# A change to a kernel

A Trainium2 kernel in Tile. Each change is traced through the code before it is run; then its result is given, and at the end why.

## The inputs

From the reference program:

~~~python
kernel_name = 'mk_conv_preact_d4_conv_nhwc128_35ac63'
~~~

The reference program's inputs, by name, type and shape:

~~~text
x: float32 [4, 56, 56, 128]
L0_conv_wq: float32 [128, 128]
L0_conv_bq: float32 [128]
L0_conv_wk: float32 [128, 128]
L0_conv_bk: float32 [128]
L0_conv_wv: float32 [128, 128]
L0_conv_bv: float32 [128]
L0_conv_wo: float32 [128, 128]
L0_conv_bo: float32 [128]
L0_conv_w1: float32 [128, 512]
L0_conv_b1: float32 [512]
L0_conv_w2: float32 [512, 128]
L0_conv_b2: float32 [128]
L0_conv_g1: float32 [128]
L0_conv_be1: float32 [128]
L0_conv_g2: float32 [128]
L0_conv_be2: float32 [128]
L1_conv_We: float32 [128, 256]
L1_conv_be: float32 [128]
L1_conv_Wn: float32 [128, 256]
L1_conv_bn: float32 [128]
L2_conv_wK: float32 [2, 1, 32, 16, 16, 2]
L2_conv_wKs: float32 [32, 1]
L2_conv_bKs: float32 [32]
L2_conv_wQ: float32 [2, 1, 32, 16, 16, 2]
L2_conv_wQs: float32 [32, 1]
L2_conv_bQs: float32 [32]
L2_conv_wV: float32 [2, 1, 32, 16, 16, 2]
L2_conv_wVs: float32 [32, 1]
L2_conv_bVs: float32 [32]
L2_conv_wP: float32 [2, 32, 1, 32, 32, 2]
L2_conv_wPs: float32 [1, 32]
L2_conv_bPs: float32 [1]
L2_conv_wM0: float32 [2, 1, 1, 32, 32, 2]
L2_conv_wM0s: float32 [1, 1]
L2_conv_bM0s: float32 [1]
L2_conv_wM1: float32 [2, 1, 1, 32, 32, 2]
L2_conv_wM1s: float32 [1, 1]
L2_conv_bM1s: float32 [1]
L2_conv_norm_g: float32 [6]
L2_conv_norm_b: float32 [6]
L3_conv_W: float32 [128, 128, 3, 1]
L3_conv_b: float32 [128]
~~~

## The kernel

This version passes the check below. Parts that the changes do not touch are left out, as marked.

~~~python
import functools
import math
from contextlib import ExitStack
import numpy as np
import concourse.bacc as bacc
import concourse.bass as bass
import concourse.tile as tile
from concourse import mybir
from concourse.bass_utils import run_bass_kernel_spmd
F32 = mybir.dt.float32
AF = mybir.ActivationFunctionType
ALU = mybir.AluOpType
AX = mybir.AxisListType
PSUM = bass.MemoryType.PSUM
DRAM = bass.MemoryType.DRAM
P = 128
B = 4
HH = 56
# ... lines 19 to 59 left out
def pack(arrays):
    rest, parts, places = {}, {}, {}
    for n, a in arrays.items():
        p = pack_of(n)
        if p is None:
            rest[n] = a
            continue
        flat = a.reshape(len(a), -1)
        c = sum(f.shape[1] for f in parts.setdefault(p, []))
        parts[p].append(np.pad(flat, ((0, P - len(a)), (0, 0))))
        places.setdefault(p, []).append((n, a.shape, c))
    return {**rest, **{"pack_" + p: np.concatenate(f, 1) for p, f in parts.items()}}, places
# ... lines 72 to 151 left out
def layer_norm(k, pool, psum, src, dst, g, be):
    nc = k.nc
    for j0 in range(0, NBLK, 4):
# ... lines 155 to 167 left out
        for q, j in enumerate(js):
# ... lines 169 to 171 left out
            nc.scalar.activation(dst[:, blk(j)], dst[:, blk(j)], AF.Identity, bias=be)
def evac(k, i, out, ps, bias):
    if i % 2:
        k.nc.scalar.activation(out, ps, AF.Identity, bias=bias)
# ... lines 176 to 182 left out
def window_attention(k, w, xw, xf):
    nc, tc = k.nc, k.tc
    scale = 1.0 / math.sqrt(32.0)
    with ExitStack() as es:
        big = es.enter_context(tc.tile_pool(name="w_big", bufs=1))
        wk = es.enter_context(tc.tile_pool(name="w_wk", bufs=2))
# ... lines 189 to 209 left out
        for p0 in range(0, NPAIR, 4):
# ... lines 211 to 222 left out
            nc.vector.tensor_reduce(red, smf, AX.X, ALU.max)
            nc.gpsimd.tensor_sub(smf, smf, bc(red, 2, T2))
            nc.scalar.activation(smf, smf, AF.Exp, scale=scale)
            den = wk.tile([T2, 16], F32, tag="den", name="w_den")
            nc.vector.tensor_reduce(den, smf, AX.X, ALU.add)
# ... lines 228 to 248 left out
def fast_windows(k, w, xw, xf, mr, shift, beside, Q, K, V, h1, inverse):
    nc, tc = k.nc, k.tc
    scale = 1.0 / math.sqrt(32.0)
    heads = [slice(32 * h, 32 * h + 32) for h in range(4)]
    halves = [slice(0, 64), slice(64, P)]
    N = 8 * WIN
# ... lines 255 to 258 left out
    with ExitStack() as es:
        big = es.enter_context(tc.tile_pool(name="w_big", bufs=1))
        wk = es.enter_context(tc.tile_pool(name="w_wk", bufs=2))
# ... lines 262 to 283 left out
        turns = 0
        def bank():
            nonlocal turns
            if source:
                return source[0]()
            turns += late
            if turns % 2:
# ... lines 291 to 294 left out
        def norm(g):
            out, x = fixed[g % BUFS][0][:, :N], xw[:, g * N:(g + 1) * N]
            if g < 2:
                nc.scalar.activation(out, x, AF.Identity, bias=shift, scale=mr[:, 1:2])
            else:
                apply_norm(k, out, x, mr)
        def project(g):
# ... lines 302 to 311 left out
            nc.scalar.activation(kT[:, :N], pk[:, :N], AF.Identity, bias=w.bk)
# ... lines 313 to 315 left out
        def score(g):
# ... lines 317 to 324 left out
            nc.scalar.activation(pT[:, :16 * WIN].rearrange("p (a n) -> p a n", a=2), ss[:, :, :8 * WIN], AF.Exp,
                                 scale=scale, bias=k.wkeys)
# ... lines 327 to 369 left out
        def root(i):
            nc.scalar.activation(inverse[:, i, :], roots[i][:, :N], AF.Sqrt, scale=1024.0, bias=eps)
# ... lines 372 to 380 left out
        def attended(g):
            nonlocal chunk
            b = group(g)
            for dst, wt, bias in ((Q, w.fq, w.fbq), (K, w.fk, w.fbk)):
                pm = bank()
                nc.tensor.matmul(pm[:, :N], wt, h1[:, b], start=True, stop=True)
                nc.scalar.activation(dst[:, b], pm[:, :N], AF.Identity, bias=bias)
# ... lines 388 to 399 left out
        def step(root):
            nonlocal root_next
            if begun and (root or not root_next):
                root_next = next(steps, None) == "root"
# ... lines 404 to 424 left out
        while not root_next and next(steps, "end") not in ("root", "end"):
# ... lines 426 to 430 left out
        for _ in steps:
            pass
    rest = [((attended, 2),), ((divide, 3),)] + [((attended, g), (divide, g + 1)) for g in range(3, 7)]
    rest.append(((attended, 7),))
    def finish(n):
        for stage, g in rest[n]:
            stage(g)
    def use(banks):
        source.append(banks)
        return finish, len(rest)
    return use
def global_attention(k, w, xf):
    nc, tc = k.nc, k.tc
    scale = 1.0 / math.sqrt(32.0)
    with ExitStack() as es:
        big = es.enter_context(tc.tile_pool(name="a_big", bufs=1))
        wk = es.enter_context(tc.tile_pool(name="a_wk", bufs=3))
# ... lines 448 to 474 left out
        for p in range(2):
            rows = slice(0, 97)
            for c in range(NKC):
                cs = slice(c * KC, (c + 1) * KC)
                for j in range(NBLK):
                    for i in range(2):
                        pm = psum.tile([P, 512], F32, tag="mm", name="a_p1")
                        nc.tensor.matmul(pm[:KC, :NB], qa[rows, p, i, cs], ka[rows, p, blk(j)], start=True, stop=True)
                        nc.vector.tensor_reduce(mx7[:, c, i, j:j + 1], pm[:KC, :NB], AX.X, ALU.max)
            mx = wk.tile([KC, NKC, 2], F32, name="a_mx")
            nc.vector.tensor_reduce(mx, mx7, AX.X, ALU.max)
# ... lines 486 to 493 left out
            for j in range(NBLK):
                po = psum.tile([P, 512], F32, tag="acc", name="a_po")
                for c in range(NKC):
# ... lines 497 to 501 left out
                    nc.scalar.activation(pT, ss[:, :, :NB], AF.Exp, scale=scale)
# ... lines 503 to 506 left out
                for i in range(2):
# ... lines 508 to 511 left out
                    nc.scalar.activation(oT[o, blk(j)], oT[o, blk(j)], AF.Identity, bias=w.bv[o])
# ... lines 513 to 523 left out
def fast_layer(k, w, xw, xf, x1, st, beside, mr, shift):
    nc, tc = k.nc, k.tc
    scale = 1.0 / math.sqrt(32.0)
    heads = [slice(32 * h, 32 * h + 32) for h in range(4)]
    half = (slice(0, 64), slice(64, 128))
    with ExitStack() as es:
# ... lines 530 to 537 left out
        wk = es.enter_context(tc.tile_pool(name="f_wk", bufs=2))
# ... lines 539 to 542 left out
        blocks = [Env() for _ in range(NBLK)]
        queue, ready = [], []
# ... lines 545 to 584 left out
        def values(room):
            while ready and room > 0:
                j, c, part = ready.pop(0)
                if room == 1 and part == WHOLE:
                    part = slice(0, NB // 2)
                    ready.insert(0, (j, c, slice(NB // 2, NB)))
# ... lines 591 to 593 left out
        def remainder(j):
# ... lines 595 to 599 left out
            nc.scalar.activation(blocks[j].p24, ss[:, 0:2, :NB], AF.Exp, scale=scale)
        def finish(j, left=None):
# ... lines 602 to 616 left out
            def rest():
# ... lines 618 to 621 left out
            if j == NBLK - 1:
                return rest
            rest()
# ... lines 625 to 631 left out
        def deviation(i0, m, n):
# ... lines 633 to 636 left out
            nc.scalar.activation(r, pm[:32 * m, n, :NB], AF.Sqrt, scale=1024.0, bias=eps[:32 * m])
# ... lines 638 to 645 left out
        N = 8 * WIN
        parts = [slice(wi * N, (wi + 1) * N) for wi in range(8)]
        made = {}
        def hidden(wi):
            hT = made[wi] = ring[:, 4 * (wi % 2):4 * (wi % 2) + 4, :N]
            for f in range(4):
                nc.tensor.matmul(pm[:, f, :N], w.f1[:, f * P:(f + 1) * P], oT[:, parts[wi]], start=True, stop=True)
# ... lines 653 to 661 left out
        def result(wi):
            ts, hT = parts[wi], made.pop(wi)
# ... lines 664 to 682 left out
        with tc.manual_schedule(engines={mybir.EngineType.PE, mybir.EngineType.Activation, mybir.EngineType.DVE}):
            t, special, n_bank = 0, 0, 0
            def scores(n):
# ... lines 686 to 694 left out
                nc.scalar.activation(ring[:, slot:slot + m, :], ss[:, :m, :NB], AF.Exp, scale=scale)
# ... lines 696 to 704 left out
            for n in range(n_rest):
# ... lines 706 to 708 left out
                ready.extend(queue)
                queue.clear()
            turn = 0
            while t < 96 * NBLK:
                scores(0)
                scores(1)
                room = ROOM[turn % 4] + (len(ready) > 3)
# ... lines 716 to 721 left out
                ready.extend(queue)
                queue.clear()
                if special < NBLK and t >= 96 * special + 7 and (not special or hasattr(blocks[special - 1], "raw")):
# ... lines 725 to 730 left out
                    if not j:
                        ready.append((0, 24, WHOLE))
                    else:
                        started = hasattr(blocks[j], "po")
                        finish(j - 1, j if started else None)
                        if not started:
                            ready.append((j, 24, WHOLE))
# ... lines 738 to 740 left out
            while ready:
# ... lines 742 to 781 left out
        for i, (n, bias) in enumerate((("bvo", w.bo), ("fbq", w.bq), ("fbk", w.bk), ("fbv", w.bv))):
# ... lines 783 to 792 left out
def norm_steps(k, x, b, wk, psum):
# ... lines 794 to 814 left out
    for o in (slice(0, 4 * NB), slice(4 * NB, TOK)):
        nc.scalar.activation(sq[:, o], x[:, o], AF.Square, bias=t[:, 0:1], scale=mr[:, 1:2])
    k.squares[b] = sq
    yield
def input_norms(k, x, pool, wk, psum, weights):
# ... lines 820 to 834 left out
    def longest(b):
        for n in range(NBLK * b // 4, (NBLK * b + NBLK) // 4):
            nc.vector.tensor_reduce(tops[:, n:n + 1], banks.pop(n)[:, :NB], AX.X, ALU.max)
    ps = psum.tile([1, 2, 2, 2, P], F32, tag="z_p", name="z_p", bufs=1)
    def fill(n):
        for _ in range(n):
# ... lines 841 to 843 left out
    work = weights(ps)
    for _ in range(NBLK + 1):
        next(steps[0])
    for b in range(1, B):
        for n in range(NBLK + 1):
            next(steps[b])
            if n in (1, 4):
                next(steps[b - 1])
# ... lines 852 to 854 left out
            if n == 5 and b == 3:
                next(work)
# ... lines 857 to 860 left out
    next(steps[3])
    products(2)
    longest(2)
    next(steps[3])
    next(work)
    next(work)
# ... lines 867 to 869 left out
    nc.vector.tensor_reduce(top, tops, AX.X, ALU.max)
# ... lines 871 to 873 left out
    next(work)
    nc.vector.tensor_reduce(k.longest, pt[0:1, :P], AX.X, ALU.max)
    fill(4)
def score_bounds(k, w, bounds, wk, ps, limits=(76.0, 64.0)):
# ... lines 878 to 890 left out
        for i, (wt, bias) in enumerate(((w.wq, w.bq), (w.wk, w.bk))):
# ... lines 892 to 904 left out
    for layer in range(2):
        norm = wk.tile([1, 2, 2, 4], F32, name="z_norm%d" % layer, bufs=1)
        both, limit = bounds[layer]
        nc.vector.tensor_reduce(norm, both.rearrange("p i a (h d) -> p i a h d", h=4), AX.X, ALU.add)
        bounds[layer] = norm, limit
    yield
def scores_are_small(k, bounds, pool, wk):
# ... lines 912 to 921 left out
    nc.vector.tensor_reduce(top, most.rearrange("p a h -> p (a h)"), AX.X, ALU.max)
# ... lines 923 to 925 left out
def mlp(k, w, xf, xw, x1, st):
    nc, tc = k.nc, k.tc
    N = 8 * WIN
    with ExitStack() as es:
        big = es.enter_context(tc.tile_pool(name="m_big", bufs=1))
        wk = es.enter_context(tc.tile_pool(name="m_wk", bufs=2))
        psum = es.enter_context(tc.tile_pool(name="m_ps", bufs=2, space=PSUM))
        y = big.tile([P, TOK], F32, name="m_y")
        parts = [slice(wi * N, (wi + 1) * N) for wi in range(8)]
        def hidden(ts):
            hT = wk.tile([P, 4, N], F32, name="m_hT")
            for f in range(4):
                ph = psum.tile([P, 512], F32, tag="mm", name="m_ph", bufs=4)
                nc.tensor.matmul(ph[:, :N], w.f1[:, f * P:(f + 1) * P], y[:, ts], start=True, stop=True)
                nc.scalar.activation(hT[:, f, :], ph[:, :N], AF.Gelu, bias=w.fb1[:, f:f + 1])
            return hT
        es.enter_context(tc.manual_schedule(engines={mybir.EngineType.PE, mybir.EngineType.Activation,
                                                     mybir.EngineType.DVE}))
        squares, roots = {}, {}
        root = wk.tile([P, 1], F32, name="m_root")
        nc.scalar.activation(root, k.eps, AF.Sqrt)
        def central(wi):
            pc = psum.tile([P, 512], F32, tag="mm", name="m_pc", bufs=4)
            yb = y[:, parts[wi]]
            nc.tensor.matmul(pc[:, :N], k.centre, xf[:, parts[wi]], start=True, stop=True)
            squares[wi] = wk.tile([P, N], F32, name="m_sq", bufs=3)
            if wi < 4:
                nc.scalar.activation(squares[wi], pc[:, :N], AF.Square)
                nc.vector.tensor_copy(yb, pc[:, :N])
            else:
                nc.scalar.copy(yb, pc[:, :N])
                nc.gpsimd.tensor_mul(squares[wi], yb, yb)
        def deviation(wi):
            pv = psum.tile([P, 512], F32, tag="v", name="m_pv")
            nc.tensor.matmul(pv[:, :N], k.ones_c, squares.pop(wi), start=True, stop=True)
            roots[wi] = wk.tile([P, N], F32, name="m_r", bufs=8)
            nc.scalar.activation(roots[wi], pv[:, :N], AF.Sqrt, bias=k.eps)
        def divide(wi):
            if wi < 8:
                r = roots.pop(wi)
                nc.vector.reciprocal(r, r)
                nc.vector.tensor_mul(y[:, parts[wi]], y[:, parts[wi]], r)
        for n in range(10):
            if n < 8:
                central(n)
            if 1 <= n < 5:
                deviation(n - 1)
            elif n > 5:
                deviation(n - 2)
            if n == 3:
                divide(0)
        divide(1)
        divide(2)
        def image_rows(wi, i0, i1):
            r0 = (7 * wi + 3 + i0) % HH
            return x1[:, r0:r0 + i1 - i0, :]
        def statistics(wi):
            for i0, i1 in (((0, 7),) if wi < 7 else ((0, 4), (4, 7))):
                nc.vector.bn_stats(st[:, wi + (i0 > 0), :], image_rows(wi, i0, i1).rearrange("p l n -> p (l n)"))
        def windows(t):
            return t.rearrange("p (w i j) -> p w i j", w=8, i=7)
        ahead = hidden(parts[0])
        for wi, ts in enumerate(parts):
            hT = ahead
            if wi < 7:
                ahead = hidden(parts[wi + 1])
            else:
                nc.scalar.activation(root, k.eps, AF.Sqrt)
            po = psum.tile([P, 512], F32, tag="acc", name="m_po")
            for f in range(4):
                nc.tensor.matmul(po[:, :N], w.w2[:, f, :], hT[:, f, :], start=(f == 0), stop=(f == 3))
            divide(wi + 3)
            if wi < 7:
                nc.vector.scalar_tensor_tensor(xf[:, ts], po[:, :N], w.b2, xf[:, ts], ALU.add, ALU.add)
                if wi:
                    statistics(wi - 1)
                add, a, x = nc.gpsimd.tensor_add, windows(xf[:, ts]), windows(xw[:, ts])
            else:
                nc.vector.scalar_tensor_tensor(xf[:, ts], xf[:, ts], w.b2, xw[:, ts], ALU.add, ALU.add)
                statistics(6)
                add, a, x = nc.vector.tensor_add, windows(xf[:, ts]), windows(po[:, :N])
            for i0, i1 in (((0, 7),) if wi < 7 else ((0, 4), (4, 7))):
                rows = image_rows(wi, i0, i1)
                add(rows[:, :, 3:52].rearrange("p i (w j) -> p w i j", w=7), a[:, 0:7, i0:i1, :], x[:, 0:7, i0:i1, :])
# ... lines 1010 to 1016 stand in the diff
    M = HH // 4
    quarters = [slice(32 * q, 32 * q + 32) for q in range(4)]
    with ExitStack() as es:
        big = es.enter_context(tc.tile_pool(name="e_big", bufs=1))
        wk = es.enter_context(tc.tile_pool(name="e_wk", bufs=2))
        psum = es.enter_context(tc.tile_pool(name="e_ps", bufs=1, space=PSUM))
        def bank():
            return psum.tile([P, 512], F32, tag="mm", name="e_mm")
        xg = big.tile([P, TOK], F32, name="e_xg")
        shift = wk.tile([P, 1], F32, name="e_shift", bufs=1)
        ready = {}
        def normed(j):
            if j < 2:
                apply_norm(k, xg[:, blk(j)], xf[:, blk(j)], mr)
            elif j < NBLK:
                nc.scalar.activation(xg[:, blk(j)], xf[:, blk(j)], AF.Identity, bias=shift, scale=mr[:, 1:2])
        def project(j):
            if j >= NBLK:
                return
            pa = [psum.tile([P, 512], F32, name="e_pa", bufs=4) for r in range(4)]
            pc = psum.tile([P, 512], F32, tag="e_pc", name="e_pc", bufs=2)
            def first(r):
                nc.tensor.matmul(pa[r][:, :NB], w.W1[:, r, :], xg[:, blk(j)], start=True, stop=True)
            first(0)
            xm = xg[:, blk(j)].rearrange("p (l m) -> p l m", l=8)
            for r, o in enumerate(quarters):
                for q in range(4):
                    nc.tensor.matmul(pc[quarters[q], 8 * M * r:8 * M * (r + 1)].rearrange("p (l m) -> p l m", l=8),
                                     w.nW2[:, o], xm[:, :, M * q:M * (q + 1)], start=True, stop=True)
            for r in range(1, 4):
                first(r)
            c = wk.tile([P, 4, 8, M], F32, name="e_c")
            a = wk.tile([P, 4, NB], F32, name="e_a")
            ready[j] = pc, pa, c, a
        def evacuate(j, part):
            if j >= NBLK:
                return
            pc, pa, c, a = ready[j]
            for r in range(2 * part, 2 * part + 2):
                nc.scalar.activation(a[:, r, :], pa[r][:, :NB], AF.Identity, bias=w.be[:, r:r + 1])
                if r == 0:
                    nc.scalar.copy(c.rearrange("p r l m -> p (r l m)"), pc[:, :NB])
            if part == 1:
                nc.scalar.activation(xf[:, blk(j)], xf[:, blk(j)], AF.Identity, bias=w.bn)
        def terms(j, m, t, r0, r1, e):
            pc, _, c, a = ready[j]
            if e == "d":
                c = pc[:, :NB].rearrange("p (r l m) -> p r l m", r=4, l=8)
            cm = bc(c[:, r0:r1, :, m], 3, HH)
            am = a[:, r0:r1, :].rearrange("p r (l n) -> p r l n", l=8)
            if e == "d":
                nc.vector.tensor_tensor(t, am, cm, ALU.max)
            else:
# ... lines 1070 to 1075 stand in the diff
        def begun(j):
            po = psum.tile([P, 512], F32, tag="mm", name="e_po")
            nc.tensor.matmul(po[:, :NB], w.Wn[:, 0, :], xg[:, blk(j)], start=True, stop=False)
            return po
        def output(j, sums, po=None):
            if po is None:
                po = begun(j)
            nc.tensor.matmul(po[:, :NB], w.Wn[:, 1, :], sums, start=False, stop=True)
            return po
        def finish(j, po):
            nc.vector.scalar_tensor_tensor(xf[:, blk(j)], po[:, :NB], w.nbn, xf[:, blk(j)], ALU.max, ALU.add)
        with tc.manual_schedule(engines={mybir.EngineType.PE, mybir.EngineType.Activation, mybir.EngineType.DVE}):
            idle = psum.tile([P, 512], F32, tag="e_pc", name="e_idle", bufs=2)
            def fill(n):
                for _ in range(n):
                    nc.tensor.matmul(idle[:, :3 * P], k.ident, bc(k.ones, 1, 3), start=True, stop=True)
            mr = group_norm_factors(k, wk, bank, st, fill)
            nc.vector.tensor_scalar(shift, mr[:, 0:1], mr[:, 1:2], -1.0, ALU.mult, ALU.mult)
            for j in range(2):
                normed(j)
            project(0)
            for part in range(2):
                evacuate(0, part)
            project(1)
            last = po = None
# ... lines 1101 to 1113 stand in the diff
                             [g for g, e in enumerate(turns) if e == "d"][:3] + [turns.index("p")]}
                    for r in range(4):
                        for g, t in early.items():
                            terms(j, ms[g], t[:, r:r + 1], r, r + 1, turns[g])
                for g, e in enumerate(turns):
# ... lines 1119 to 1131 stand in the diff
                                             start=(g == 0), stop=(g == len(turns) - 1))
                    if g == 3 and po is not None:
                        finish(j - 2, po)
                    if g == 5:
                        evacuate(j + 1, 0)
                    if g == 7:
                        evacuate(j + 1, 1)
                    if g == 10:
                        normed(j + 2)
                    if g == 6 and end:
                        po = output(*last)
                    if g == 9 and end:
                        finish(j - 1, po)
                    if g == 11:
                        for r in range(4):
                            nc.tensor.matmul(acc[quarters[r], :NB].rearrange("p (l n) -> p l n", l=8), w.S[:, 1, :],
                                             bc(rest[:, r, :], 2, HH), start=False, stop=False)
# ... lines 1149 to 1157 stand in the diff
                    idle = psum.tile([P, 512], F32, tag="e_pc", name="e_idle", bufs=2)
                    fill(2)
                if last and not end:
                    po = output(*last)
                project(j + 2)
                last = j, sums
            po = output(*last, po)
            fill(2)
            finish(NBLK - 1, po)
def edge_weights(k, w, pool):
    for n, t in (("nW2", w.W2), ("nbn", w.bn)):
        r = pool.tile(list(t.shape), F32, name="e_" + n)
        k.nc.vector.tensor_scalar_mul(r, t, -1.0)
        setattr(w, n, r)
def l1_host(i):
    We, Wn = i["L1_conv_We"], i["L1_conv_Wn"]
    W1 = np.broadcast_to(We[:, :P].T.reshape(P, 4, 1, 32), (P, 4, 4, 32)).reshape(P, 4, P)
    S = np.tile(np.eye(32, dtype=np.float32), (4, 1))
    return {
        "w1_W1": W1, "w1_W2": We[:, P:].T, "w1_be": np.tile(i["L1_conv_be"].reshape(4, 32).T, (4, 1)),
        "w1_Wn": Wn.T.reshape(2, P, P).transpose(1, 0, 2), "w1_bn": i["L1_conv_bn"].reshape(P, 1),
        "w1_S": np.stack((S, -S), 1),
    }
NPIX = 56 * 128
ND = 28 * 64
RS = np.r_[0:14, 40:56]
RR = np.r_[0:14, 42:56]
C_BLOCKS_S = ((0, 1, 0), (1, 9, 1), (9, 16, 1))
C_BLOCKS_R = ((16, 24, 0), (24, 32, 0), (32, 33, 1))
ORDER = np.array([[16 * (i // 8) + 8 * half + i % 8 for i in range(h2, 16, 2) for half in range(2)] for h2 in range(2)])
def l2_constants():
    f = np.float32
    c = {}
    w, col, h = np.arange(128), np.arange(33), np.arange(56)
    a = 2 * np.pi * np.outer(w, col) / 128
    c["fw"] = np.stack([np.cos(a), -np.sin(a)], 1)
    def fh(freqs, scale):
        t = 2 * np.pi * np.outer(h, freqs) / 56
        x = [np.concatenate([np.cos(t), -np.sin(t)], 1), np.concatenate([np.sin(t), np.cos(t)], 1)]
        n = len(freqs)
        ix = [np.concatenate([-m[:, n:], m[:, :n]], 1) for m in x]
        return np.stack([np.stack(x, 1), np.stack(ix, 1)], 1) * scale
    def pad(m):
        return np.concatenate([m, np.zeros(m.shape[:-1] + (64 - m.shape[-1],))], -1)
    s = math.sqrt(ND) / NPIX
    r = np.arange(28)
    neg = np.zeros((28, 28))
    neg[r, -r % 28] = 1
    sym = np.zeros((64, 64))
    sym[:28, :28] = (np.eye(28) + neg) / 2
    sym[28:56, 28:56] = (np.eye(28) - neg) / 2
    def stacked(m):
        o = np.zeros((2, 64) + m.shape[2:])
        o[:, :56] = np.moveaxis(m, 1, 0)
        return o.reshape((P,) + m.shape[2:])
    c["fs"] = np.stack([stacked(pad(fh(RS, v)).transpose(0, 2, 1, 3).reshape(56, 2, P))
                        for v in (s, s * math.sqrt(2))], 1)
    fr = [stacked(pad(fh(RR, v))[:, 0]) for v in (s * math.sqrt(2), s)]
    c["fr"] = np.stack([fr[0], fr[1] @ sym], 1)
    v = fh(np.arange(56), 1.0 / NPIX)
    c["fx"] = stacked(v[:, 0])
    c["fv"] = np.concatenate([v, np.zeros((8,) + v.shape[1:]), v, np.zeros((8,) + v.shape[1:])])
    t = 2 * np.pi * np.outer(np.arange(56), h) / 56
    c["gh"] = np.stack([np.concatenate([np.cos(t), -np.sin(t)]), np.concatenate([np.sin(t), np.cos(t)])], 1)
    a = 2 * np.pi * np.outer(np.arange(32), w) / 128
    ck = np.where(np.arange(32) == 0, 1.0, 2.0)[:, None]
    c["gw"] = np.concatenate([np.stack([ck * np.cos(a), -ck * np.sin(a)], 1)] * 4)
    c["gv"] = np.concatenate([np.stack([ck ** 0.5 * np.cos(a), -ck ** 0.5 * np.sin(a)], 1)] * 4)
    m = np.zeros((2, 64, 4))
    for ri in range(2):
        for n, r in enumerate(RS):
            m[:, 30 * ri + n] = (2 * (0 < r < 14), r not in (40, 41), 0 < r < 14, 0.5)
            if r == 42:
                m[:, 30 * ri + n] = (ri == 0, 1, 1, 1)
    c["qm"] = m.reshape(P, 4)
    m = np.zeros((2, 4, 16, 5))
    for ri in range(2):
        for n, r in enumerate((12, 13, 40, 41)):
            m[ri, n, :] = (r < 14, 0, r >= 40, 1, 2 * ri - 1)
            m[ri, n, 0, 0] *= 2
# ... lines 1238 to 1240 left out
def l2_host(i):
# ... lines 1242 to 1265 left out
    at = [list(RS).index(r) for r in (12, 13, 40, 41)]
    other = at[2:] + at[:2]
    apart = np.zeros((2, 4, 16, 2, 2, 2, HEADS), f)
    for x, rows in enumerate((at, other)):
# ... lines 1270 to 1306 left out
    w["ms"] = every(np.concatenate([g[n].ravel() for n in ("wM0s", "bM0s", "wM1s", "bM1s")]))
    return {"w2_" + n: v for n, v in w.items()}
def normed_images(k, w, st, b, wk, bank, xp, xad, xat):
    nc = k.nc
    def tiny(name):
        return wk.tile([P, HH], F32, name="s_" + name, bufs=1)
# ... lines 1313 to 1347 left out
    nc.scalar.activation(t1, var, AF.Sqrt, bias=k.eps)
# ... lines 1349 to 1371 left out
    def normed():
        for t in range(0, HH, 14):
            if b == B - 1:
                nc.scalar.activation(x[:, t:t + 14, :], x[:, t:t + 14, :], AF.Identity, bias=t1, scale=mr[:, 1:2])
# ... lines 1376 to 1385 left out
    nc.scalar.activation(d, d, AF.Sqrt, bias=k.eps)
# ... lines 1387 to 1395 left out
    wk, psum = pools
# ... lines 1397 to 1410 left out
    wk, psum = pools
# ... lines 1412 to 1441 left out
def spectra(k, w, st, xat, images, bulk):
# ... lines 1443 to 1446 left out
    with ExitStack() as es:
        wk = es.enter_context(tc.tile_pool(name="s_wk", bufs=2))
# ... lines 1449 to 1457 left out
        def fill(n):
            for _ in range(n):
                nc.tensor.matmul(idle[:, :3 * P], k.ident, bc(k.ones, 1, 3), start=True, stop=True)
        def go_on(n):
            for _ in range(n):
                next(norm, None)
        for n in range(4):
            next(first[0])
# ... lines 1466 to 1469 left out
        for b in range(B):
            for n, _ in enumerate(sample_spectra(k, st, b, (wk, psum), zs.pop(b))):
                go_on(4 if b == 0 and n < 7 else 2 if b and n > 8 else 1)
                if b < B - 1 and n in (2, 5, 7, 9):
                    next(first[b + 1])
# ... lines 1475 to 1500 left out
def score_weights(nc, pool, qk, qkr, qks, m, out):
    for x in range(2):
# ... lines 1503 to 1510 left out
        if qk.shape[3] > 1:
            s = pool.tile([P, HEADS], F32, tag="s", name="q_skip")
            nc.gpsimd.tensor_scalar_mul(s, qks[:, x], m[:, 1:2])
            rest = qk[:, x, 0, 1:, :]
            nc.gpsimd.tensor_add(rest, rest, bc(s, 1, rest.shape[1]))
# ... lines 1516 to 1529 left out
def attention_weights(k, I, w, st):
    nc, tc = k.nc, k.tc
    g, g4 = st.g, st.g4
    with ExitStack() as es:
        big = es.enter_context(tc.tile_pool(name="q_big", bufs=1))
        wk = es.enter_context(tc.tile_pool(name="q_wk", bufs=2))
        psum = es.enter_context(tc.tile_pool(name="q_ps", bufs=2, space=PSUM))
        T = big.tile([P, B, 64], F32, name="q_T")
# ... lines 1538 to 1547 left out
        at = st.AT.rearrange("p (i f) b t -> p b i f t", f=2)
# ... lines 1549 to 1561 left out
        def make(bp, c, n, b2):
# ... lines 1563 to 1571 left out
            elif n:
# ... lines 1573 to 1603 left out
        def softmax(bp, bank, less, scale, ends=((0, 1),)):
            red, den = {}, {}
            for i in range(2):
                red[i] = st.atp.tile([P, 16], F32, tag="red", name="q_red", bufs=2)
                nc.vector.tensor_reduce(red[i], sc[:, 2 * bp + i], AX.X, ALU.max)
                less(sc[:, 2 * bp + i], sc[:, 2 * bp + i], bc(red[i], 2, HH))
                nc.scalar.activation(sc[:, 2 * bp + i], sc[:, 2 * bp + i], AF.Exp, scale=1.0 / math.sqrt(ND))
                yield
            for end in ends:
                for i in end:
                    den[i] = st.atp.tile([P, 16], F32, tag="den", name="q_den", bufs=2)
                    nc.vector.tensor_reduce(den[i], sc[:, 2 * bp + i], AX.X, ALU.add)
                    nc.vector.reciprocal(den[i], den[i])
                    scale(sc[:, 2 * bp + i], sc[:, 2 * bp + i], bc(den[i], 2, HH))
                    yield
                for i in end:
                    b = 2 * bp + i
                    for i0 in range(0, 8, 4):
# ... lines 1622 to 1626 left out
                        nc.scalar.copy(at[:, b, i0:i0 + 4], pt[:112].rearrange("p i (f t) -> p i f t", f=2))
# ... lines 1628 to 1631 left out
        for _ in range(4):
# ... lines 1633 to 1635 left out
        for n, item in enumerate(seq):
# ... lines 1637 to 1647 left out
            if n >= 3 and between and (item[0] == 0 or n % 4 == 2 and n > 38) and next(between[0], 0) == 0:
                between.pop(0)
        for steps in between:
            for _ in steps:
                pass
    return functools.partial(softmax, 1)
def attend(k, I, w, st, dd, xat, xm, softmax, beside, psum):
    nc, tc = k.nc, k.tc
    with ExitStack() as es:
        mk = es.enter_context(tc.tile_pool(name="x_wk", bufs=1))
        wk = es.enter_context(tc.tile_pool(name="u_wk", bufs=2))
# ... lines 1659 to 1665 left out
        turns = [(g, n, bp) for g in range(4) for n in (1, 2, 0) for bp in range(2)]
        ds, ready, taken = {}, {}, [0]
        def prepare(turn):
            if turn == len(turns):
                return
            g, n, bp = turns[turn]
# ... lines 1672 to 1691 left out
            ready[turn] = x, px
# ... lines 1693 to 1703 left out
        def fill(n):
            for _ in range(n):
# ... lines 1706 to 1708 left out
        for turn, (g, n, bp) in enumerate(turns):
            cs = slice(8 * g, 8 * g + 8)
            x, px = ready.pop(turn)
            po = psum.tile([P, 512], F32, tag="b", name="u_po")
            left = 16
            for i in range(2):
                for h0, m, e in (shares if turn else first)[left < 16]:
# ... lines 1716 to 1729 left out
                    for step in steps.get((turn, left), ()):
                        next(step)
# ... lines 1732 to 1735 left out
                if left == 8:
                    prepare(turn + 1)
                    if turn > 2:
                        next(mixing, None)
                    if turn > 3:
                        next(beside, None)
# ... lines 1742 to 1745 left out
            elif n == 2:
                nc.scalar.activation(re, pc, AF.Copy, scale=-1.0)
            else:
                late = [(re, re, pc), (im, im, pc)]
        for add in late:
            nc.vector.tensor_add(*add)
def mix_images(k, I, w, st, wk, bank, xat, xm):
    nc = k.nc
    halves = (slice(0, HH), slice(64, 64 + HH))
    parts = [(bp, w0) for bp in range(2) for w0 in range(0, P, 16)]
    loaded = {}
    def load(u):
        if u < len(parts):
            bp, w0 = parts[u]
# ... lines 1760 to 1805 left out
    for u, (bp, w0) in enumerate(parts):
# ... lines 1807 to 1820 left out
CONV_WEIGHTS = ("M0", "M0rev", "M1", "M1rev", "ms", "nb")
def conv_weights(k, w, pool):
    nc = k.nc
    def times(out, x, f):
        nc.scalar.activation(out, x, AF.Identity, scale=f)
    def plus(out, x, y):
        nc.scalar.activation(out, x, AF.Identity, bias=y)
# ... lines 1828 to 1836 left out
    for m, rev in ((w.M0, w.M0rev), (w.M1, w.M1rev)):
        plus(m[:, 0, 0:1], m[:, 0, 0:1], rev[:, 0:1])
        nc.scalar.activation(m[:, 1, 0:1], rev[:, 1:2], AF.Identity, bias=m[:, 1, 0:1], scale=-1.0)
# ... lines 1840 to 1843 left out
    times(w.bg, w.nb[:, 2:3], w.ms[:, 0:1])
    plus(w.bg, w.bg, w.nb[:, 3:4])
    plus(w.bg, w.bg, w.ms[:, 1:2])
    yield
    plus(w.bo, w.nb[:, 1:2], w.nb[:, 5:6])
    times(w.nms, w.ms[:, 2:3], -1.0)
    times(w.g12, w.ng[:, 1:2], w.ng[:, 2:3])
    times(w.g12m, w.g12, w.ms[:, 0:1])
# ... lines 1852 to 1865 left out
    def add(self, engine, cost, run, after=(), takes=(), gives=(), lag=0.0, table=None):
        op = Env()
        op.engine, op.cost, op.run, op.after, op.lag, op.table = engine, cost, run, list(after), lag, table
# ... lines 1869 to 1897 left out
def half_sample(k, w, st, plan, b, half, whole, pools, rows, x2d, xm):
    nc = k.nc
    wk, bank, banks = pools.wk, pools.bank, pools.banks
    T, G = HH // 2, HH // 8
# ... lines 1902 to 1904 left out
    count = [0]
    def buf(n):
        count[0] += 1
        return n, me + (count[0],)
    def tile_of(shape, tag):
        return wk.tile(shape, F32, tag=tag, name="o_" + tag, bufs=plan.buffers.get(tag, 6))
    def slots(x, i):
        return x.rearrange("p (g s) h -> p s g h", s=4)[:, 2 * i:2 * i + 2]
    def op(engine, cost, after=(), takes=(), gives=(), **kw):
        return lambda run: plan.add(engine, cost, run, after, takes, gives, **kw)
    def padded(name, t, after):
        @op("POOL", 0.4, after, [t])
        def clear():
            V[name] = x = tile_of([P, T, 64], "t")
            nc.gpsimd.memset(x[:, :, HH:], 0.0)
        return clear
    def over_h(y, name, after, d, v):
        @op("PE", 2.2, after, [d, v])
        def run():
            V[name] = pv = banks()
            V.v = tile_of([P, G, 112], "v")
# ... lines 1926 to 1944 left out
    def over_w(src, after, gives=()):
        d, z = buf("d"), buf("z")
        @op("PE", 3.2, after, [d, z])
        def run():
            V.w = ps = banks()
            V.z = tile_of([P, T // 2, 2, 32], "z")
# ... lines 1951 to 1958 left out
    def weighted(m, after, z, y, dc=None):
        muls, t = [], [buf("t0"), buf("t1")]
        prev = after
        for x in range(2):
            d = buf("d")
            def product(x=x):
                V["p%d" % x] = pd = banks()
                V["t%d" % x] = tile_of([112, T, 32], "t%d" % x)
# ... lines 1967 to 1972 left out
            def mul(x=x):
# ... lines 1974 to 1976 left out
                if dc is not None and x == 0:
                    V[dc] = tile_of([1, T], "dc")
# ... lines 1979 to 1981 left out
        def total():
            V.y = tile_of([112, T, 32], "y")
# ... lines 1984 to 1988 left out
    def sums(name, lhsT, src, n, after, gives):
# ... lines 1990 to 1997 left out
        def reduce():
            V[name] = tile_of([P, G], name)
            nc.vector.tensor_reduce(V[name], L.ps[:, :G * n].rearrange("p (g x) -> p g x", g=G), AX.X, ALU.add)
# ... lines 2001 to 2009 left out
    def everywhere(src, n, after, outs):
# ... lines 2011 to 2018 left out
        def copies():
            ps = L.ps[:, :4 * n * G].rearrange("p (s x g) -> p s x g", s=4, x=n)
            for i, (name, gain) in enumerate(outs):
                V[name] = tile_of([P, T], name)
# ... lines 2023 to 2030 left out
    def squares(src, after, sq):
        ops = []
        for i in range(2):
            def run(i=i):
                if i == 0:
                    V.sq = tile_of([P, T, HH], "sq")
# ... lines 2037 to 2042 left out
    def load_a():
        V.a = tile_of([P, T, HH], "a")
# ... lines 2045 to 2059 left out
        def add(i=i):
# ... lines 2061 to 2064 left out
    def squares_of_att(i):
        if i == 0:
            V.sq = tile_of([P, T, HH], "sq")
# ... lines 2068 to 2076 left out
    def roots():
        V.r = tile_of([P, 2, G], "r")
        nc.scalar.activation(V.r[:, 0], V.s1, AF.Sqrt, bias=k.eps)
        nc.scalar.activation(V.r[:, 1], V.s1, AF.Sqrt, bias=w.eps2, scale=w.c1)
    @op("DVE", 0.4, [roots])
    def inverses():
        nc.vector.reciprocal(V.r, V.r)
        V.e = tile_of([P, G], "e")
# ... lines 2085 to 2110 left out
    if not half:
        @op("SP", 0.5, [var] + rows.before_x, [("x", b)], lag=6.0)
        def load_x():
            whole.x = pools.x().tile([P, HH + 2, HH], F32, tag="x", name="o_x")
            whole.gs, whole.nl, whole.na = (tile_of(s, n) for s, n in (([P, 8, 6], "gs"), ([P, HH], "nl"),
# ... lines 2116 to 2125 left out
    def constant():
        nc.scalar.activation(xh(), xh(), AF.Identity, bias=w.bo)
# ... lines 2128 to 2144 left out
    def spread_copy():
        V.dcs = tile_of([P, G], "dcs")
# ... lines 2147 to 2157 left out
    for i in range(2):
        def add3(i=i):
            for u in range(2):
                nc.vector.scalar_tensor_tensor(slots(V.a, i)[:, u], slots(V.g[:, :, :HH], i)[:, u], w.ms[:, 2:3],
# ... lines 2162 to 2185 left out
    def sums_a():
        nc.vector.tensor_reduce(whole.nl[:, t0:t0 + T], xh(), AX.X, ALU.add)
    @op("DVE", 3.0, whole.done[-2:])
    def sums_l():
        nc.vector.tensor_reduce(whole.na[:, half], xh().rearrange("p l a -> p a l"), AX.X, ALU.add)
    whole.sums = (whole.sums if half else []) + [sums_a, sums_l]
def last_layer(k, w, plan, b, whole, pools, out):
    nc = k.nc
    wk, bank, banks = pools.wk, pools.bank, pools.banks
    V = Env()
    count = [0]
    def buf(n):
        count[0] += 1
        return n, (b, count[0])
    def tile_of(shape, tag):
        return wk.tile(shape, F32, tag=tag, name="o_" + tag, bufs=plan.buffers.get(tag, 2))
    def op(engine, cost, after=(), takes=(), gives=(), **kw):
# ... lines 2203 to 2207 left out
    def aggregate():
        V.mv = tile_of([P, 2], "mv")
# ... lines 2210 to 2215 left out
    def deviations():
        f = tile_of([P, 8], "lf")
# ... lines 2218 to 2229 left out
    def scale():
        nc.vector.reciprocal(V.r, V.r)
        V.wr = tile_of([P, 3, P], "wr")
# ... lines 2233 to 2241 left out
    @op("DVE", 1.2, [scale, over_l], (), [b3])
    def offsets():
# ... lines 2244 to 2247 left out
        V.nl = tile_of([P, HH + 2], "nlp")
# ... lines 2249 to 2251 left out
        V.na = tile_of([P, 3, HH], "nap")
# ... lines 2253 to 2263 left out
    def rows():
        V.s12 = tile_of([P, 2, HH], "s12")
# ... lines 2266 to 2268 left out
    for i, (j, n) in enumerate(pieces):
        d, o = buf("d"), buf("o")
        def spread(i=i, j=j, n=n):
            V["o%d" % i] = x = tile_of([P, 16, HH], "o")[:, :n]
            nc.gpsimd.tensor_add(x, bc(V.s12[:, 0, j:j + n], 2, HH), bc(V.s12[:, 1, :], 1, n))
        def convolve(i=i, j=j, n=n):
            V["d%d" % i] = pd = banks()
            for u in range(n // 8):
                for t in range(3):
                    at = (j + 8 * u + t) * HH
                    nc.tensor.matmul(pd[:, u, :NB], V.wr[:, t, :], flat()[:, at:at + NB], start=(t == 0), stop=(t == 2))
        def add(i=i, n=n):
            o2 = V["o%d" % i].rearrange("p (u l) a -> p u (l a)", l=8)
            nc.vector.tensor_add(o2, o2, V["d%d" % i][:, :n // 8, :NB])
        def relu(i=i):
            nc.scalar.activation(V["o%d" % i], V["o%d" % i], AF.Relu)
# ... lines 2285 to 2289 left out
        p2 = plan.add("PE", 0.3 * n, convolve, [scale] + whole.done, [d])
# ... lines 2291 to 2294 left out
def attended_rows(k, st, plan, bp, pools):
    nc = k.nc
    T = HH // 2
# ... lines 2298 to 2301 left out
    for c0 in range(0, 32, 8):
# ... lines 2303 to 2314 left out
        for b, half in units:
            def copy_rows(b=b, half=half, c0=c0, L=L, dve=dve):
                o = rows.y[b, half][:, :, c0:c0 + 8].rearrange("p t c -> p c t")
                at = 64 * (b % 2) + T * half
                (nc.vector.tensor_copy if dve else nc.scalar.copy)(o, L.pt[:112, :, at:at + T])
# ... lines 2320 to 2353 left out
def outputs(k, w, st, ys, x2d, xm, out, psum):
    tc = k.tc
    with ExitStack() as es:
        pools = Env()
        pools.wk = es.enter_context(tc.tile_pool(name="o_wk", bufs=2))
        opened, taken = [], [0]
        def filled(t, out):
            for _ in range(plan.idle):
# ... lines 2362 to 2385 left out
        wholes = [Env() for _ in range(B)]
# ... lines 2387 to 2417 left out
def build(k, packs, I, out):
    nc, tc = k.nc, k.tc
    with ExitStack() as es:
# ... lines 2421 to 2438 left out
        with tc.tile_pool(name="w01", bufs=1) as wp, tc.tile_pool(name="io", bufs=1) as io:
            with ExitStack() as pre:
                xs = pre.enter_context(tc.tile_pool(name="i_x", bufs=B - 1))
                x = [xw] + [xs.tile([P, TOK], F32, name="i_x") for _ in range(B - 1)]
# ... lines 2443 to 2457 left out
                def weights(ps):
                    steps = score_bounds(k, w0, bounds, wk, ps)
                    next(steps)
                    added = attention_bias(k, w0, wp)
                    yield
                    next(steps)
# ... lines 2464 to 2494 left out
            with small.Else():
# ... lines 2496 to 2499 left out
                with tc.tile_pool(name="n_x", bufs=2) as xs, tc.tile_pool(name="n_ps", bufs=2, space=PSUM) as psum:
                    for b in range(B - 1):
                        xp = xs.tile([P, HH, HH], F32, name="n_x")
                        nc.sync.dma_start(xp, x2d[b])
                        for _ in normed_images(k, w2, st, b, io, lambda: psum.tile([P, 512], F32, name="n_ps"), xp,
# ... lines 2505 to 2522 left out
        with tc.tile_pool(name="xh", bufs=1) as xp:
# ... lines 2524 to 2549 left out
        w2.slot = es.enter_context(tc.tile_pool(name="slot", bufs=1)).tile([P, 4, P], F32, name="slot")
# ... lines 2551 to 2570 left out
~~~

## The check

Each version is built for the chip and then run in the instruction-level simulator with its race detector on. The run must end, and the outputs must be finite and agree with the reference within bounds. A version can fail by a data race, a semaphore race, a deadlock, NaN or inf, wrong values, a read of memory that it has not written, or a refusal by the build. The simulator fills memory that was never written with NaN and refuses most reads of bytes that still belong to an earlier tile. Tile gives a tile its slot at its first write; tiles of one tag take their slots in the order in which the code first writes them, while other ready work may be reordered; a deadlock over slots is found when the kernel is built. The race detector takes semaphore waits and drains, with what follows from them, as order. Queue order serves between TensorE's matmuls and transposes, except in the row-tile case below; on another engine it does not order a compute instruction's write after an earlier compute instruction's read, whatever the distance. It also counts as data races, when nothing orders them, two engines on one PSUM bank and 32-partition quadrant, reads included; two matmuls from different row tiles of one tiling mode into one bank and quadrant; and two Pool instructions in which different Q7 cores both read or both write the same 16 partitions, the cores being counted from each operand's start partition. A wait on an engine's compute instruction covers its earlier compute instructions. Most reads of SBUF or PSUM bytes last written under another tensor's name are refused, padding included.

## Change 1, to the kernel above

~~~diff
--- before.py
+++ after.py
@@ -1010,7 +1010,7 @@
                 add(rows[:, :, 52:56], a[:, 7, i0:i1, 0:4], x[:, 7, i0:i1, 0:4])
                 add(rows[:, :, 0:3], a[:, 7, i0:i1, 4:7], x[:, 7, i0:i1, 4:7])
         statistics(7)
-EDGE_TURNS, EDGE_END = "ddpddpsdpdpddp", "ddpddpdpdpdddd"
+EDGE_TURNS, EDGE_END = "ddpddpdpdpsddp", "ddpddpdpdphddd"
 def edge_layer(k, w, x1, st):
     nc, tc = k.nc, k.tc
     xf = x1.rearrange("p l n -> p (l n)")
@@ -1070,6 +1070,17 @@
                 nc.gpsimd.tensor_sub(t, am, cm)
                 tf = t.rearrange("p r l n -> p (r l n)")
                 nc.scalar.activation(tf, tf, AF.Relu)
+        def singles(j, m):
+            t = tile_of("a", 2)
+            yield t
+            _, _, c, a = ready[j]
+            less = wk.tile([P, 2, 8], F32, name="e_less")
+            nc.scalar.activation(less, c[:, 0:2, :, m], AF.Identity, scale=-1.0)
+            for r in range(2):
+                for l in range(8):
+                    nc.scalar.activation(t[:, r, l, :], a[:, r, HH * l:HH * (l + 1)], AF.Relu, bias=less[:, r, l:l + 1])
+                    if l % 4 == 3:
+                        yield
         def tile_of(e, n=4):
             return wk.tile([P, n, 8, HH], F32, tag="e_%s%d" % (e, n), name="e_t" + e,
                            bufs=2 if n < 4 else 7 if e == "d" else 4)
@@ -1101,13 +1112,15 @@
             for j in range(NBLK):
                 end = j == NBLK - 1
                 turns = EDGE_END if end else EDGE_TURNS
-                nd, ns = turns.count("d"), turns.count("s")
+                nd, ns, nh = turns.count("d"), turns.count("s"), turns.count("h")
                 acc = psum.tile([P, 512], F32, name="e_acc")
                 rest = wk.tile([P, 4, 8], F32, name="e_rest")
-                at, ms = {"d": 0, "p": nd + ns, "s": nd}, []
+                at, ms = {"d": 0, "p": nd + ns + nh, "s": nd, "h": nd}, []
                 for e in turns:
                     ms.append(at[e])
                     at[e] += 1
+                work = singles(j, nd)
+                single = next(work)
                 early = {}
                 if j == 0:
                     early = {g: tile_of(turns[g]) for g in
@@ -1119,13 +1132,15 @@
                     m = ms[g]
                     if g in early:
                         parts = [(early[g], 0)]
-                    elif e == "s":
-                        parts = [(tile_of("d", 2), 0), (tile_of("p", 2), 2)]
-                        for t, r in parts:
-                            terms(j, m, t, r, r + 2, "p" if r else "d")
+                    elif e in "sh":
+                        e = "p" if e == "s" else "d"
+                        parts = [(single, 0), (tile_of(e, 2), 2)]
+                        terms(j, m, parts[1][0], 2, 4, e)
                     else:
                         parts = [(tile_of(e), 0)]
                         terms(j, m, parts[0][0], 0, 4, e)
+                    if g in (2, 4, 6, 8):
+                        next(work)
                     for t, r0 in parts:
                         for r in range(t.shape[1]):
                             nc.tensor.matmul(acc[quarters[r0 + r], :NB], w.S[:, 0, :], t[:, r].rearrange("p l n -> p (l n)"),
@@ -1149,9 +1164,11 @@
                         if end:
                             po = begun(j)
                     if g == 8:
-                        if ns:
-                            nc.vector.tensor_reduce(rest[:, 0:2], ready[j][2][:, 0:2, :, 0:nd + 1], AX.X, ALU.add)
-                        nc.vector.tensor_reduce(rest[:, 2 if ns else 0:4], ready[j][2][:, 2 if ns else 0:4, :, 0:nd], AX.X, ALU.add)
+                        if nh:
+                            nc.vector.tensor_reduce(rest[:, 0:2], ready[j][2][:, 0:2, :, 0:nd], AX.X, ALU.add)
+                            nc.vector.tensor_reduce(rest[:, 2:4], ready[j][2][:, 2:4, :, 0:nd + 1], AX.X, ALU.add)
+                        else:
+                            nc.vector.tensor_reduce(rest, ready[j][2][:, :, :, 0:nd], AX.X, ALU.add)
                 sums = wk.tile([P, NB], F32, name="e_sums")
                 nc.scalar.copy(sums, acc[:, :NB])
                 if end:
~~~

### Trace

Step 1. The diff, hunk by hunk.
- Constants: new `EDGE_TURNS` and `EDGE_END` strings; the `s` turn moves from g=6 to g=10, and an `h` appears at g=10 of the end string.
- `singles(j, m)`: a generator on ScalarE. New tile tag `e_a2` (2 bufs, [P,2,8,56]), new tile `e_less` [P,2,8], reads of `c` and `a`.
- Loop head: `nh`, the m indices per letter, `work` and `single = next(work)`.
- Turn body: the split turn takes quarters 0-1 from `single` and 2-3 from a `p` or `d` two-quarter tile; `next(work)` at g 2, 4, 6, 8.
- `rest`: the DVE correction sums change their index ranges.

Step 2. Constants. `M = HH // 4` is 14, so each string must cover m = 0..13 once. "ddpddpdpdpsddp" has d at 0,1,3,4,6,8,11,12 (8), p at 2,5,7,9,13 (5), s at 10. "ddpddpdpdphddd" has d at 0,1,3,4,6,8,11,12,13 (9), p at 2,5,7,9 (4), h at 10. Both total 14. With `at`, the normal block gives d 0..7, s 8, p 9..13; the end block gives d 0..8, h 9, p 10..13. Every m occurs exactly once.

Step 3. Is the algebra still right? A `d` term is max(a, c), and c comes from `w.nW2`, the negated weight, so relu(a − c) = max(a, c) − c. The −c is supplied by `rest` through `w.S[:, 1, :]`, which holds −S. A `p` term is relu(a − c) and wants no correction.
- Normal block: quarters 0-1 at m=8 come from `singles`, Relu(a + less) with less = −c, hence no correction. Quarters 2-3 take `e = "p"`, hence no correction. The sum over `0:nd` = 0:8 for all quarters matches.
- End block: quarters 0-1 at m=9 come from `singles`, so `0:nd` = 0:9. Quarters 2-3 take `e = "d"`, so they need m=9 as well, and `0:nd + 1` = 0:10 gives it.
Both sets of corrections agree with the terms.

Step 4. Is `single` fully written before the matmuls at g=10? The opening `next(work)` runs to `yield t`. The call at g=2 writes `less`, then r=0 l=0..3, and yields at l=3. The call at g=4 writes r=0 l=4..7; g=6 writes r=1 l=0..3; g=8 writes r=1 l=4..7 and yields. That is four yields for four calls, so no StopIteration arises, and all 16 runs of 56 elements fill the 2x8x56 tile. The first read is at g=10, `parts = [(single, 0), ...]`. No NaN bytes remain.

Step 5. Are the sources of `singles` ready? For j=0, `evacuate(0, part)` runs for both parts before the loop, writing `a` for r=0..3 and `c` through `nc.scalar.copy`. For j=3, `evacuate(3, 0)` and `evacuate(3, 1)` run at g=5 and g=7 of block 2. For j=6 they run in block 5. `ready[j]` is filled by `project`, which precedes each. The generator unpacks `ready[j]` only at g=2, after these. The source is the SBUF `c`, so no new PSUM access appears on ScalarE.

Step 6. Same-engine hazard: `less` is written by one ACTIVATE and read as bias by the next. Queue order alone would not make that safe, but these are tile accesses inside the Tile context, which tracks the read-after-write and emits the wait; `manual_schedule` sits around passing code that already relies on such waits, for example `tensor_scalar(shift, ...)` read by `normed` and the `mr` operands. No hand-written semaphore is added.

Step 7. Operands. `less[:, r, l:l + 1]` is [P,1], a legal per-partition bias, per the Trainium skill's ScalarE page. Input `a[:, r, 56l:56l+56]` and output `t[:, r, l, :]` are both [P,56] fp32 in SBUF. `c[:, 0:2, :, m]` is [P,2,8] with inner step 14, matching `less`. For `h`, DVE `tensor_tensor` takes `am` from SBUF and `cm` from the PSUM `pc`: one PSUM input, the permitted count. For `s`, GpSimd subtracts SBUF tiles only. `terms(j, m, parts[1][0], 2, 4, e)` has shapes [P,2,8,56] throughout.

Step 8. Matmuls at g=10: `single` feeds `quarters[0]` and `quarters[1]`, the other tile `quarters[2]` and `quarters[3]`. Each quarter gets one matmul per m. `start=(g == 0)` still falls on a four-quarter `d` turn, the rest matmul at g=11 has neither flag, and `stop` falls at g=13 with four quarters. All use the same 128 contraction rows, so different row tiles do not arise.

Step 9. Could slots deadlock? `e_a2` gets one tile per block; block j+2 writes at its g=2 need block j's g=10 matmuls, which are earlier on PE. `e_less` is released by ScalarE reads within the block. `e_p2` has one tile per block for j<6, `e_d2` one in all. The `d` four-quarter tiles number 8 or 9 per block on 7 slots; the ninth in the last block needs only its early matmuls. At j=0 `early` picks g 0, 1, 3 and the p at g=2, as before: three `d` slots and one of four `p` slots. ScalarE singles at g=8 depend on no later PE work, so PE waiting at g=10 closes no cycle.

Step 10. `rest` at g=8 reads `c` and is consumed at g=11. All four quarters are written in either branch: whole in the `else`, halves 0:2 and 2:4 otherwise. The `pc` slot of block j is still read at g=12 and 13 and reused only after the block by `project(j + 2)` or the late `idle`.

Step 11. Space: `e_a2` adds 2 x 3584 = 7168 bytes per partition, `e_less` a little. Printed tiles of `e_wk` and `e_xg` come to roughly 134,400 bytes with it. The enclosing pools in `build` are left out, so a full total cannot be formed; about 76 KiB remains for them out of 208.

Step 12. Weighing. The riskiest new access is the g=10 read of `single`; the four `next(work)` calls at `g in (2, 4, 6, 8)` close it. The corrections match the split turn in both strings. The remaining doubt is the unseen SBUF total. The forecast is that the version passes.

Verdict before the run: it passes the check (chance of passing: 87 in 100).

### Result

The version passed the check.

## Why change 1 passed

A near version read memory that it had not written, or went out of bounds:

~~~text
RuntimeError: Attempt to read data for sbuf tensor e_ta_3458 (id: 177) accessed memory that's potentially conflicting with
  - f_va_386 (line 533, 
~~~

From that version to this one:

~~~diff
--- before.py
+++ after.py
@@ -1079,8 +1079,7 @@
             for r in range(2):
                 for l in range(8):
-                    if l % 4 == 0:
+                    nc.scalar.activation(t[:, r, l, :], a[:, r, HH * l:HH * (l + 1)], AF.Relu, bias=less[:, r, l:l + 1])
+                    if l % 4 == 3:
                         yield
-                    nc.scalar.activation(t[:, r, l, :], a[:, r, HH * l:HH * (l + 1)], AF.Relu, bias=less[:, r, l:l + 1])
-            yield
         def tile_of(e, n=4):
             return wk.tile([P, n, 8, HH], F32, tag="e_%s%d" % (e, n), name="e_t" + e,
@@ -1141,5 +1140,5 @@
                         parts = [(tile_of(e), 0)]
                         terms(j, m, parts[0][0], 0, 4, e)
-                    if e == "p" and g < 9:
+                    if g in (2, 4, 6, 8):
                         next(work)
                     for t, r0 in parts:
~~~

The place most easily broken is the read of `single` at g=10, where the PE consumes both of its quarters. `yield t` answers the opening `next(work)`. Each later `yield` stands after the ACTIVATE at `l % 4 == 3`, so four resumptions write l 0-3 and 4-7 for r=0, then for r=1. `if g in (2, 4, 6, 8):` makes exactly four, all before g=10 in either string.

The near version's generator yielded before each group, plus once at the end, so it needed five resumptions; the first made only `less`. Its guard `if e == "p" and g < 9:` fires at g=2, 5 and 7, three times in both strings. Those calls gave `less`, r=0 l 0-3 and r=0 l 4-7. Nothing wrote r=1, yet the matmuls at g=10 read it. The message names an `e_ta` tensor and bytes conflicting with `f_va`, an earlier tile; the r=1 half is the likely range.

The deciding rule is the stated check: most reads of bytes that still belong to an earlier tile are refused, and the matmuls' read of `single` is one of them.

On a chip. No chip run of this version is shown, and a pass in the simulator leaves that open.

The trace in hindsight. The forecast was right. Step 4 decided it: four yields for four calls, 2 x 8 runs of 56, all before g=10. Recounted, this holds.

Step 6 is false where it offers "`tensor_scalar(shift, ...)` read by `normed`" as an example of a same-engine wait: that write is on VectorE and the read on ScalarE. Its point about `less` rests on Tile tracking dependencies.

Step 10 is false in "still read at g=12 and 13" for the first six blocks: g=13 there is a `p` turn, which reads the SBUF `c`; the last `pc` read is at g=12. Only the last block reads it at g=13.

Step 11 left the outer pools uncounted; the result settles that the build found space and no slot deadlock.

To carry over. When a tile is filled piecemeal by a generator, count the resumptions it needs, including any that write nothing, against the calls made before the first read, for every turn string.
